# A change to a kernel

A Trainium2 kernel in Tile for eight cores. Each change is traced through the code before it is run; then its result is given, and at the end why.

## The inputs

From the reference program:

~~~python
kernel_name = 'mk_adaln_d1_jaxref_r8_5e3a0b'
~~~

The reference program's inputs, by name, type and shape, before any split over the cores:

~~~text
L0_attn_x: bfloat16 [4, 1024, 128]
L0_attn_W_q: bfloat16 [128, 128]
L0_attn_W_k: bfloat16 [128, 128]
L0_attn_W_v: bfloat16 [128, 128]
L0_attn_W_o: bfloat16 [128, 128]
L0_ffn_sg: bfloat16 [352, 128]
L0_ffn_su: bfloat16 [352, 128]
L0_ffn_sd: bfloat16 [128, 352]
L0_ffn_rg: bfloat16 [7, 352, 128]
L0_ffn_ru: bfloat16 [7, 352, 128]
L0_ffn_rd: bfloat16 [7, 128, 352]
L0_ffn_wr: bfloat16 [7, 128]
L0_ffn_rb: bfloat16 [7]
L0_c: bfloat16 [4, 128]
L0_wmod: bfloat16 [128, 768]
~~~

## The kernel

This version passes the check below.

~~~python
import numpy as np
import ml_dtypes
import concourse.bass as bass
import concourse.tile as tile
from concourse import mybir
BF = mybir.dt.bfloat16
F32 = mybir.dt.float32
I32 = mybir.dt.int32
U32 = mybir.dt.uint32
ALU = mybir.AluOpType
ACT = mybir.ActivationFunctionType
AX = mybir.AxisListType
NT = 22
I_DIM = 352
EPS = 1e-5
def input_shard_spec():
    return {
        "L0_attn_x": (("core_a", "core_b"), None, None),
        "L0_c": (("core_a", "core_b"), None),
    }
def _tables():
    bf = ml_dtypes.bfloat16
    d = 8
    inv = 10000.0 ** (-2.0 * np.arange(4, dtype=np.float64) / d)
    pos = np.arange(1024, dtype=np.float64)
    ang = pos[None, :] * inv[:, None]
    cos = np.cos(ang)
    sin = np.sin(ang)
    ck = np.zeros((128, 1024))
    sk = np.zeros((128, 1024))
    for p in range(128):
        i = (p % 8) // 2
        ck[p] = cos[i]
        sk[p] = -sin[i] if p % 2 == 0 else sin[i]
    tok = np.arange(1792)
    tok = tok // 128 * 128 + tok % 64 * 2 + tok % 128 // 64
    cp_, sp_ = ck[:, tok[:1024]], sk[:, tok[:1024]]
    ktab = np.concatenate([cp_[:, :512], sp_[:, :512], cp_[:, 512:], sp_[:, 512:]], axis=1).astype(bf)
    sc = 1.0 / np.sqrt(8.0)
    qtab = np.zeros((2, 128, 128 + 512 * 2))
    k = np.arange(128)[:, None]
    i = np.arange(64)[None, :]
    j = tok[None, :]
    kk = tok[:128, None]
    mrow = np.zeros((2, 128, 1792))
    for par in range(2):
        mrow[par] = np.where(j <= 2 * k + par + 768, 0.0, -1e30)
        qtab[par, :, 0:64] = np.where(kk <= 2 * i + par, 0.0, -30000.0)
        qtab[par, :, 64:128] = np.where(kk <= 2 * i + par, 1.0, 0.0)
        for g in range(2):
            sl = slice(512 * g + par, 512 * g + 512, 2)
            qtab[par, :, 128 + 512 * g : 384 + 512 * g] = ck[:, sl] * sc
            qtab[par, :, 384 + 512 * g : 640 + 512 * g] = sk[:, sl] * sc
    qtab = qtab.astype(bf)
    cst = np.zeros((128, 128 + 128 + 16 + 8))
    cst[:, 0:128] = np.eye(128)
    for p in range(128):
        cst[p ^ 1, 128 + p] = 1.0
        cst[p, 256 + p // 8] = 1.0
    cst[:, 272:280] = np.arange(8)[None, :]
    return ktab, qtab, cst.astype(bf), mrow.astype(bf)
def kernel(tc, ins, outs):
    nc = tc.nc
    out = outs[0]
    V, S, G, T = nc.vector, nc.scalar, nc.gpsimd, nc.tensor
    ktab_np, qtab_np, cst_np, mrow_np = _tables()
    mrow_d = nc.inline_tensor(mrow_np, name="mrow")
    ktab_d = nc.inline_tensor(ktab_np, name="ktab")
    qtab_d = nc.inline_tensor(qtab_np, name="qtab")
    cst_d = nc.inline_tensor(cst_np, name="cst")
    x_in = ins["L0_attn_x"]
    with (
        tc.sbuf_pool(name="const", bufs=1) as cp,
        tc.sbuf_pool(name="work", bufs=2) as wp,
        tc.sbuf_pool(name="pp", bufs=8) as pp,
        tc.psum_pool(name="acc", bufs=1) as ap,
        tc.psum_pool(name="aux", bufs=1) as xp,
        tc.tile_pool(name="dram", bufs=2, space=bass.MemoryType.DRAM) as dp,
    ):
        NOSYNC = mybir.DependencyInfo(mybir.DependencyClass.NoSync, mybir.DependencyReason.DATA)
        def after(a, b):
            tc.add_manual_dep(a.ins, b.ins.name, NOSYNC, reason="order")
        def aux(shape, dt=F32, name="aux"):
            return xp.tile(shape, dt, tag="aux", name=name)
        zz = cp.tile([128, 288], BF, name="zz")
        V.memset(zz[:], 0.0)
        hp_cm = tc.psum_pool(name="hp", bufs=6)
        hp = hp_cm.__enter__()
        def head(shape, dt=F32, name="head"):
            return hp.tile(shape, dt, tag="hp", name=name)
        wmt = head([128, 512], name="warm")
        def warm(n):
            for _ in range(n):
                T.matmul(wmt[:, 0:256], zz[:, 0:128], zz[:, 0:256], start=True, stop=True)
        with tc.manual_schedule(engines={mybir.EngineType.PE}):
            parp = T.snap(T.partition_id() % 2)
            warm(11)
        xt = cp.tile([128, 2, 2, 2, 128], BF, name="xt")
        xv = x_in[0, :, :].rearrange("(f k p j) d -> f k p j d", f=2, k=2, j=2)
        cst = cp.tile([128, 280], BF, name="cst")
        cT = cp.tile([128, 1], BF, name="cT")
        wmod = cp.tile([128, 768], BF, name="wmod")
        wnat = cp.tile([128, 4, 128], BF, name="wnat")
        ktab = cp.tile([128, 2, 2, 512], BF, name="ktab")
        qtab = cp.tile([128, 1152], BF, name="qtab")
        xq = cp.tile([128, 4, 128], BF, name="xq")
        gT = cp.tile([128, 1, NT * 128], BF, name="gT")
        uT = cp.tile([128, 1, NT * 128], BF, name="uT")
        dnat = cp.tile([128, NT * 128], BF, name="dnat")
        dsc = cp.tile([128, NT * 128], BF, name="dsc")
        dT = cp.tile([128, NT, 128], BF, name="dT")
        usp = cp.tile([128, 12, 128], BF, name="usp")
        wr = cp.tile([16, 128], BF, name="wr")
        rb = cp.tile([128, 8], BF, name="rb")
        epst = cp.tile([128, 1], F32, name="epst")
        V.memset(epst[:], EPS)
        V.memset(wr[:], 0.0)
        V.memset(rb[:], -1e30)
        sp = nc.sync
        S.preload_act_table_set("natural_log_exp_and_others")
        wn = ["L0_attn_W_q", "L0_attn_W_k", "L0_attn_W_v", "L0_attn_W_o"]
        ktv = ktab_d[:, :].rearrange("p (f c t) -> p f c t", f=2, c=2)
        sp.dma_start(out=xt[:, 0], in_=xv[0].rearrange("k p j d -> p k j d"))
        sp.dma_start(out=cT[:], in_=ins["L0_c"][:, :].rearrange("o d -> d o"))
        sp.dma_start(out=cst[:], in_=cst_d[:, :])
        sp.dma_start(out=wnat[:, 1, :], in_=ins[wn[1]][:, :])
        sp.dma_start(out=wmod[:, 0:256], in_=ins["L0_wmod"][:, 0:256])
        sp.dma_start(out=wnat[:, 0, :], in_=ins[wn[0]][:, :])
        sp.dma_start(out=ktab[:, 0, :, :], in_=ktv[:, 0, :, :])
        sp.dma_start(out=wnat[:, 2, :], in_=ins[wn[2]][:, :])
        apar = S.snap(S.partition_id() % 2)
        S.dma_start(out=qtab[:, 0:640], in_=qtab_d[bass.ds(apar, 1), :, 0:640].squeeze(0))
        pid = sp.partition_id()
        par = sp.snap(pid % 2)
        sp.dma_start(out=wmod[:, 256:768], in_=ins["L0_wmod"][:, 256:768])
        sp.dma_start(out=xt[:, 1], in_=xv[1].rearrange("k p j d -> p k j d"))
        sp.dma_start(out=ktab[:, 1, :, :], in_=ktv[:, 1, :, :])
        sp.dma_start(out=qtab[:, 640:1152], in_=qtab_d[bass.ds(par, 1), :, 640:1152].squeeze(0))
        sp.dma_start(out=wnat[:, 3, :], in_=ins[wn[3]][:, :])
        xqv = x_in[0, :, :].rearrange("(b p two) d -> two p b d", two=2, p=128)
        sp.dma_start(out=xq[:], in_=xqv[bass.ds(par, 1), :, :, :].squeeze(0))
        sp.dma_start(out=wr[0:7, :], in_=ins["L0_ffn_wr"][:, :])
        sp.dma_start(out=rb[:, 0:7], in_=ins["L0_ffn_rb"][:].unsqueeze(0).to_broadcast([128, 7]))
        sp.dma_start(out=dnat[:, 0:352], in_=ins["L0_ffn_sd"][:, :])
        sp.dma_start(
            out=dnat[:, 352:2816].rearrange("h (e i) -> h e i", e=7),
            in_=ins["L0_ffn_rd"][:, :, :].rearrange("e h i -> h e i"),
        )
        for t, s_, r_ in ((gT, "L0_ffn_sg", "L0_ffn_rg"), (uT, "L0_ffn_su", "L0_ffn_ru")):
            sp.dma_start_transpose(out=t[:, :, 0:352], in_=ins[s_][:, :])
            sp.dma_start_transpose(out=t[:, :, 352:2816], in_=ins[r_][:, :, :].rearrange("e i h -> (e i) h"))
        ident = cst[:, 0:128]
        perm = cst[:, 128:256]
        hmask = cst[:, 256:272]
        iota8 = cst[:, 272:280]
        mhalf = cp.tile([128, 4], F32, name="mhalf")
        G.memset(mhalf[:], -0.5)
        einv = cp.tile([128, 2], F32, name="einv")
        G.memset(einv[:], float(np.exp(-1.0)))
        hmf = cp.tile([128, 16], F32, name="hmf")
        G.tensor_copy(hmf[:], hmask)
        hmx = cp.tile([128, 16, 256], BF, name="hmx")
        G.tensor_copy(hmx[:], hmask.unsqueeze(2).to_broadcast([128, 16, 256]))
        maskd = qtab[:, 0:64]
        keep = qtab[:, 64:128]
        sg = cp.tile([128, 3], F32, name="sg")
        sc = cp.tile([128, 2], BF, name="sc")
        mod = cp.tile([128, 6], F32, name="mod")
        modc = cp.tile([128, 4], F32, name="modc")
        def mod_part(i0, i1):
            pm = aux([128, 512], name="pm")
            for i in range(i0, i1):
                T.matmul(pm[:, 2 * i : 2 * i + 2], wmod[:, i * 128 : i * 128 + 128], sc[:], start=True, stop=True)
            return pm
        def mod_sum(pm, i0, i1):
            V.tensor_reduce(mod[:, i0:i1], pm[:, 2 * i0 : 2 * i1].rearrange("p (i t) -> p i t", t=2), AX.X, ALU.add)
        pws = [ap.tile([128, 2, 128], BF, tag="acc", name="pw")] + [head([128, 2, 128], BF, name="pw") for _ in range(2)]
        wT = cp.tile([128, 5, 128], BF, name="wT")
        def wtrans(j):
            for i in range(1 if j == 2 else 2):
                T.transpose(pws[j][:, i, :], wnat[:, (1, 0, 2)[j], :], perm if i else ident)
        def wcopy(j):
            n = 1 if j == 2 else 2
            S.activation(wT[:, 2 * j : 2 * j + n, :], pws[j][:, 0:n, :], ACT.Copy)
        hT = cp.tile([128, 1024], BF, name="hT")
        kT = cp.tile([128, 1024], BF, name="kT")
        vau = cp.tile([128, 8, 16, 9], BF, name="vau")
        qm = cp.tile([128, 16, 2, 256], BF, name="qm")
        pz4 = [cp.tile([128, 4, 256], BF, name=f"pz4_{i}") for i in range(3)]
        pz16 = [cp.tile([128, 16, 128], BF, name=f"pz16_{i}") for i in range(2)]
        G.memset(vau[:], 1.0)
        for t in pz4 + pz16:
            G.memset(t[:, :, 0:64], 0.0)
        q3 = [cp.tile([128, 256], BF, name=f"q3_{hf}") for hf in range(2)]
        xh = [cp.tile([128, 4, 128], BF, name=f"xh_{hf}") for hf in range(2)]
        xf = [xt[:, hf].rearrange("p k j d -> p (k j) d") for hf in range(2)]
        mvs = [cp.tile([128, 4, 2], F32, name=f"mv_{hf}") for hf in range(2)]
        rss = [cp.tile([128, 4], F32, name=f"rs_{hf}") for hf in range(2)]
        def stats(hf):
            st = wp.tile([128, 4, 6], F32, name="st")
            for k in range(4):
                V.bn_stats(st[:, k, :], xf[hf][:, k, :])
            for k in range(4):
                V.bn_aggr(mvs[hf][:, k, :], st[:, k, :])
        def xhat(hf, k):
            V.tensor_scalar(xh[hf][:, k, :], xf[hf][:, k, :], mvs[hf][:, k, 0:1], rss[hf][:, k : k + 1], ALU.subtract, ALU.mult)
        def hT_out(hf, k):
            return hT[:, hf * 512 + k * 256 : hf * 512 + k * 256 + 256].rearrange("p (h j t) -> p j h t", h=2, j=2)
        def ptv(a):
            return a.rearrange("p j (h t) -> p j h t", h=2)
        def two(wi, rhs, pa_, pb_):
            T.matmul(pa_, wT[:, wi, :], rhs, start=True, stop=True)
            T.matmul(pb_, wT[:, wi + 1, :], rhs, start=True, stop=True)
        def rope(pa_, pb_, tc_, ts_, dst):
            t1 = wp.tile([128, 256], BF, name="t1")
            t2 = wp.tile([128, 256], BF, name="t2")
            V.tensor_tensor(t1[:], pa_, tc_, ALU.mult)
            V.tensor_tensor(t2[:], pb_, ts_, ALU.mult)
            return V.tensor_tensor(dst, t1[:], t2[:], ALU.add)
        def krhs(hf, k):
            c = hf * 512 + k * 256
            tb = ktab[:, hf, :, k * 256 : k * 256 + 256]
            return hT[:, c : c + 256], tb[:, 0, :], tb[:, 1, :], kT[:, c : c + 256]
        def qrhs(hf):
            o = 128 + 512 * hf
            return hT[:, hf * 512 : hf * 512 + 512].rearrange("p (k j t) -> p k j t", k=4, j=2)[:, :, bass.ds(parp, 1), :].squeeze(2), qtab[:, o : o + 256], qtab[:, o + 256 : o + 512], q3[hf][:]
        def kpart(hf, k):
            pb = aux([128, 2, 256], name="pk")
            r, tc_, ts_, dst = krhs(hf, k)
            two(0, r, pb[:, 0, :], pb[:, 1, :])
            rope(pb[:, 0, :], pb[:, 1, :], tc_, ts_, dst)
        def mask(hf, h, n=1, c=0, w=256):
            if n == 1:
                return V.tensor_scalar(qm[:, h, hf, :], q3[hf][:], hmask[:, h : h + 1], None, ALU.mult)
            return V.tensor_tensor(
                qm[:, h : h + n, hf, c : c + w],
                q3[hf][:, c : c + w].unsqueeze(1).to_broadcast([128, n, w]),
                hmx[:, h : h + n, 0:w],
                ALU.mult,
            )
        def vmm(hf):
            pv = aux([128, 4, 128], name="pv")
            for k in range(4):
                T.matmul(pv[:, k, :], hT[:, hf * 512 + k * 128 : hf * 512 + k * 128 + 128], wT[:, 4, :], start=True, stop=True)
            return vau[:, hf * 4 : hf * 4 + 4, :, 0:8], pv[:].rearrange("p k (h d) -> p k h d", d=8)
        def front0():
            stats(0)
            S.activation(sg[:, 0:1], cT[:], ACT.Exp, scale=-1.0)
            S.activation(sg[:, 1:2], sg[:, 0:1], ACT.Ln, bias=1.0)
            S.activation(sg[:, 2:3], sg[:, 1:2], ACT.Exp, scale=-1.0)
            V.tensor_tensor(sg[:, 0:1], sg[:, 2:3], cT[:], ALU.mult)
            V.tensor_copy(sc[:, 0:1], sg[:, 0:1])
            V.tensor_tensor(sc[:, 1:2], sg[:, 0:1], sc[:, 0:1], ALU.subtract)
            rr = wp.tile([128, 4], F32, name="rr")
            S.activation(rr[:], mvs[0][:, :, 1], ACT.Ln, bias=epst[:, 0:1])
            S.activation(rss[0][:], rr[:], ACT.Exp, scale=-0.5)
            wtrans(0)
            pm = mod_part(0, 2)
            mr = wp.tile([128, 1], F32, name="mr")
            V.scalar_tensor_tensor(mr[:], mvs[0][:, 3, 0:1], -1.0, rss[0][:, 3:4], ALU.mult, ALU.mult)
            S.activation(xh[0][:, 3, :], xf[0][:, 3, :], ACT.Identity, scale=rss[0][:, 3:4], bias=mr[:])
            wcopy(0)
            pts = [head([128, 2, 128], BF, name="pt")[:] for _ in range(2)]
            xhat(0, 0)
            mod_sum(pm, 0, 2)
            xhat(0, 1)
            V.tensor_scalar(modc[:, 0:1], mod[:, 1:2], 1.0, None, ALU.add)
            xhat(0, 2)
            for k in range(4):
                T.transpose(pts[k // 2][:, k % 2, :], xh[0][:, k, :], ident)
                if k == 1:
                    wtrans(1)
                    wcopy(1)
            V.tensor_scalar(hT_out(0, 0), ptv(pts[0]), modc[:, 0:1], mod[:, 0:1], ALU.mult, ALU.add)
            S.activation(hT_out(0, 1), ptv(pts[1]), ACT.Identity, scale=modc[:, 0:1], bias=mod[:, 0:1])
            warm(3)
            pk = [head([128, 256], name="pk")[:] for _ in range(4)]
            kr, kc, ks, kd = krhs(0, 0)
            two(0, kr, pk[0], pk[1])
            warm(1)
            qr, qc, qs, qd = qrhs(0)
            two(2, qr, pk[2], pk[3])
            t = [wp.tile([128, 256], BF, name=f"hr{i}", bufs=1) for i in range(4)]
            V.tensor_tensor(t[0][:], pk[0], kc, ALU.mult)
            wtrans(2)
            S.activation(t[1][:], pk[1], ACT.Copy)
            S.activation(t[3][:], pk[3], ACT.Copy)
            wcopy(2)
            dst, src = vmm(0)
            V.tensor_tensor(t[2][:], pk[2], qc, ALU.mult)
            V.tensor_tensor(t[1][:], t[1][:], ks, ALU.mult)
            V.tensor_tensor(t[3][:], t[3][:], qs, ALU.mult)
            V.tensor_tensor(kd, t[0][:], t[1][:], ALU.add)
            V.tensor_tensor(qd, t[2][:], t[3][:], ALU.add)
            S.activation(qm[:, 3, 0, :], q3[0][:], ACT.Copy, scale=hmf[:, 3:4])
            S.activation(dst, src, ACT.Copy)
            warm(4)
            for h in range(3):
                mask(0, h)
            for h in (4, 8, 12):
                mask(0, h, 4)
        def front1():
            stats(1)
            rr = wp.tile([128, 4], F32, name="rr")
            V.tensor_scalar_add(rr[:], mvs[1][:, :, 1], EPS)
            G.tensor_tensor(rss[1][:], rr[:], mhalf[:], ALU.pow)
            yield
            for k in range(4):
                xhat(1, k)
            yield
            ptb = aux([128, 4, 128], BF, name="pt")
            for k in range(4):
                T.transpose(ptb[:, k, :], xh[1][:, k, :], ident)
            for k in range(2):
                V.tensor_scalar(hT_out(1, k), ptv(ptb[:, 2 * k : 2 * k + 2, :]), modc[:, 0:1], mod[:, 0:1], ALU.mult, ALU.add)
            yield
            pb = aux([128, 2, 256], name="pk")
            r, tc_, ts_, dst = qrhs(1)
            two(2, r, pb[:, 0, :], pb[:, 1, :])
            rope(pb[:, 0, :], pb[:, 1, :], tc_, ts_, dst)
            yield
            for h in (0, 8):
                mask(1, h, 8, 0, 128)
            yield
            kpart(1, 0)
            yield
            dst, src = vmm(1)
            V.tensor_copy(dst, src)
            yield
            for h in (0, 8):
                mask(1, h, 8, 128, 128)
                yield
        cnt = {"z4": 0, "z16": 0}
        last_exp = [None]
        jobs = []
        for seg, (Q0, W, kts) in enumerate(((0, 256, (0, 1, 3, 2)), (256, 128, (0, 1, 2, 4, 5, 3)), (384, 128, (0, 1, 2, 3, 6, 7, 4, 5)))):
            for kt in kts:
                w = W - max(0, 64 * kt - Q0)
                nh = 2 * (512 // w)
                for h0 in range(0, 16, nh):
                    jobs.append((seg, Q0, W, kt, h0, nh, w))
        first = {seg: min(i for i, j in enumerate(jobs) if j[0] == seg) for seg in range(3)}
        accs = {}
        def post(ji):
            seg, Q0, W, kt, h0, nh, w = jobs[ji]
            return 64 * kt >= Q0 and (seg > 0 or w == 64)
        def score(ji):
            seg, Q0, W, kt, h0, nh, w = jobs[ji]
            nb = nh // 2
            g, qo = Q0 // 256, Q0 % 256
            scp = big([128, 2, 512], name="scp")
            diag = 64 * kt >= Q0 and not post(ji)
            bias = []
            for a in range(2 if diag else 0):
                bias.append(T.matmul(
                    scp[:, a, 0 : nb * w].rearrange("p (b c) -> p b c", b=nb)[:, :, 0:64],
                    ident,
                    maskd.unsqueeze(1).to_broadcast([128, nb, 64]),
                    start=True, stop=False, skip_group_check=True,
                ))
            for i in range(nh):
                mm = T.matmul(
                    scp[:, i // nb, (i % nb) * w : (i % nb) * w + w],
                    kT[:, kt * 128 : kt * 128 + 128],
                    qm[:, h0 + i, g, qo + W - w : qo + W],
                    start=not diag, stop=True, skip_group_check=diag,
                )
                if diag:
                    after(mm, bias[i // nb])
            return scp
        def expo(ji, scp):
            seg, Q0, W, kt, h0, nh, w = jobs[ji]
            nb = nh // 2
            odd = (W - w) % 128 == 64
            pad = 64 if odd else 0
            if odd:
                if nh == 4:
                    P = pz4[cnt["z4"] % 3]
                    cnt["z4"] += 1
                else:
                    P = pz16[cnt["z16"] % 2]
                    cnt["z16"] += 1
            else:
                P = pp.tile([128, nh, w], BF, tag="P", name="P")
            last_exp[0] = S.activation(
                P[:, :, pad : pad + w].rearrange("p (a b) c -> p a b c", a=2),
                scp[:, :, 0 : nb * w].rearrange("p a (b c) -> p a b c", b=nb),
                ACT.Exp,
            )
            return P
        def mask_post(ji, P):
            if post(ji):
                seg, Q0, W, kt, h0, nh, w = jobs[ji]
                pad = 64 if (W - w) % 128 == 64 else 0
                pd = P[:, :, pad : pad + 64]
                V.tensor_tensor(pd, pd, keep.unsqueeze(1).to_broadcast([128, nh, 64]), ALU.mult)
        def pv(ji, P):
            seg, Q0, W, kt, h0, nh, w = jobs[ji]
            nblk = W // 128
            if ji == first[seg]:
                accs[seg] = [ap.tile([128, 512], F32, tag="acc", name="acc"), None]
            acc, z0 = accs[seg]
            cb = (W - w) // 128 * 128
            for i in range(nh):
                for b in range(cb // 128, nblk):
                    a0 = b * 144 + (h0 + i) * 9
                    mm = T.matmul(
                        acc[:, a0 : a0 + 9],
                        P[:, i, 128 * b - cb : 128 * b - cb + 128],
                        vau[:, kt, h0 + i, :],
                        start=z0 is None, stop=False, skip_group_check=True,
                    )
                    if z0 is None:
                        accs[seg][1] = z0 = mm
                    else:
                        after(mm, z0)
        def attention(hooks):
            N = len(jobs)
            sc = {0: score(0), 1: score(1)}
            Ps = {}
            for ji in range(N + 1):
                if ji < N:
                    Ps[ji] = expo(ji, sc.pop(ji))
                    if ji + 2 < N:
                        sc[ji + 2] = score(ji + 2)
                for jo in sorted(Ps):
                    if jo <= ji - 1 - (2 * post(jo) or jo == first[jobs[jo][0]]) or (jo < ji and ji == N) or (jo < ji and jobs[ji][0] != jobs[jo][0]):
                        pv(jo, Ps.pop(jo))
                for h in hooks.get(ji, ()):
                    h()
                if ji < N:
                    mask_post(ji, Ps[ji])
        wrT = cp.tile([128, 8], F32, name="wrT")
        woT = cp.tile([128, 1, 128], BF, name="woT")
        identf = cp.tile([128, 128], F32, name="identf")
        wrbs = []
        def late_mod():
            mod_sum(mod_part(2, 6), 2, 6)
            G.tensor_scalar(modc[:, 1:2], mod[:, 4:5], 1.0, None, ALU.add)
            gs = cp.tile([128, 2], F32, name="gs")
            gg = cp.tile([128, 2], F32, name="gg")
            gv = mod[:].rearrange("p (a b) -> p a b", b=3)[:, :, 2]
            G.tensor_scalar(gs[:], gv, 0.0, 2.0, ALU.is_ge, ALU.mult)
            G.tensor_scalar(gs[:], gs[:], -1.0, None, ALU.add)
            G.tensor_tensor(gg[:], gs[:], gv, ALU.mult)
            G.tensor_scalar(gg[:], gg[:], 0.25, None, ALU.max)
            G.tensor_tensor(modc[:, 2:4], gg[:], gs[:], ALU.mult)
            wos = cp.tile([128, 128], BF, name="wos")
            G.tensor_scalar(wos[:], wnat[:, 3, :], modc[:, 2:3], None, ALU.mult)
            sp.dma_start_transpose(out=woT[:], in_=wos[:])
            G.tensor_copy(identf[:], ident)
            wrb = cp.tile([128, 1, 16], BF, name="wrb")
            sp.dma_start_transpose(out=wrb[:], in_=wr[:])
            wrbs.append(wrb)
        def late_u():
            G.memset(usp[:], 0.0)
            for i, (t, o) in enumerate(((2, 96), (5, 64), (8, 32), (13, 96), (16, 64), (19, 32))):
                G.tensor_copy(usp[:, 2 * i, 0:o], uT[:, 0, t * 128 : t * 128 + o])
                G.tensor_copy(usp[:, 2 * i + 1, o:128], uT[:, 0, t * 128 + o : t * 128 + 128])
        def late_d():
            V.tensor_copy(wrT[:], wrbs[0][:, 0, 0:8])
            V.tensor_scalar(dsc[:], dnat[:], modc[:, 3:4], None, ALU.mult)
            sp.dma_start_transpose(out=dT[:], in_=dsc[:])
        res = {}
        x1a = cp.tile([128, 4, 128], F32, name="x1a")
        h2a = cp.tile([128, 4, 128], BF, name="h2a")
        h2wa = cp.tile([128, 7, 4, 128], BF, name="h2wa")
        oa = cp.tile([128, 4, 16, 8], BF, name="oa")
        wall = cp.tile([128, 7, 384], BF, name="wall")
        wstr = cp.tile([128, 6, 512], BF, name="wstr")
        def norm(acc, u0, nb):
            av = acc[:, 0 : nb * 144].rearrange("p (b h e) -> p b h e", b=nb, e=9)
            rec = wp.tile([128, nb, 16], F32, name="rec")
            V.reciprocal(rec[:], av[:, :, :, 8])
            V.tensor_tensor(oa[:, u0 : u0 + nb], av[:, :, :, 0:8], rec[:].unsqueeze(3).to_broadcast([128, nb, 16, 8]), ALU.mult)
        def chain(u0, nb, late=False, dyn=False):
            bs = range(nb)
            us = bass.ds(u0, 1) if dyn else slice(u0, u0 + nb)
            o, x1, h2, h2w, xq_ = oa[:, us], x1a[:, us], h2a[:, us], h2wa[:, :, us], xq[:, us]
            po = aux([128, nb, 128], BF, name="po")
            for b in bs:
                T.transpose(po[:, b, :], o[:, b, :, :].rearrange("p h d -> p (h d)"), ident)
            oT = wp.tile([128, nb, 128], BF, name="oT")
            V.tensor_copy(oT[:], po[:])
            yield
            pa = aux([128, nb, 128], name="pa")
            for b in bs:
                T.matmul(pa[:, b, :], oT[:, b, :], woT[:, 0, :], start=True, stop=True)
            V.tensor_tensor(x1, pa[:], xq_, ALU.add)
            st = wp.tile([128, nb, 6], F32, name="st2")
            mv = wp.tile([128, nb, 2], F32, name="mv2")
            ve = wp.tile([128, nb], F32, name="ve2")
            for b in bs:
                V.bn_stats(st[:, b, :], x1[:, b, :])
            for b in bs:
                V.bn_aggr(mv[:, b, :], st[:, b, :])
            V.tensor_scalar_add(ve[:], mv[:, :, 1], EPS)
            y = wp.tile([128, nb], F32, name="y2")
            G.tensor_tensor(y[:], ve[:], mhalf[:, 0:nb], ALU.pow)
            yield
            xh = wp.tile([128, nb, 128], F32, name="xh2")
            for b in bs:
                V.tensor_scalar(xh[:, b, :], x1[:, b, :], mv[:, b, 0:1], y[:, b : b + 1], ALU.subtract, ALU.mult)
            yield
            p2 = aux([128, nb, 128], F32, name="p2")
            for b in bs:
                T.transpose(p2[:, b, :], xh[:, b, :], identf[:])
            h2f = wp.tile([128, nb, 128], F32, name="h2f")
            V.tensor_scalar(h2f[:], p2[:], modc[:, 1:2], mod[:, 3:4], ALU.mult, ALU.add)
            V.tensor_scalar(h2, p2[:], modc[:, 1:2], mod[:, 3:4], ALU.mult, ALU.add)
            yield
            pl = aux([128, nb, 8], name="pl")
            for b in bs:
                T.matmul(pl[:, b, :], h2f[:, b, :], wrT[:], start=True, stop=True)
            lg = wp.tile([128, nb, 8], F32, name="lg")
            V.tensor_tensor(lg[:], pl[:], rb[:].unsqueeze(1).to_broadcast([128, nb, 8]), ALU.add)
            m8 = wp.tile([128, nb, 8], F32, name="m8")
            i8 = wp.tile([128, nb, 8], U32, name="i8")
            for b in bs:
                V.max(m8[:, b, :], lg[:, b, :])
            dl = wp.tile([128, nb], F32, name="dl")
            V.tensor_tensor(dl[:], m8[:, :, 0], m8[:, :, 1], ALU.subtract)
            th = wp.tile([128, nb], F32, name="th")
            if not late:
                G.tensor_tensor(th[:], einv[:, 0:nb], dl[:], ALU.pow)
            for b in bs:
                V.max_index(i8[:, b, :], m8[:, b, :], lg[:, b, :])
            idf = wp.tile([128, nb, 2], F32, name="idf")
            V.tensor_copy(idf[:], i8[:, :, 0:2])
            yield
            ws = wp.tile([128, nb, 2], F32, name="ws")
            if not late:
                V.tensor_scalar_add(dl[:], th[:], 1.0)
                V.reciprocal(ws[:, :, 0], dl[:])
                V.tensor_tensor(ws[:, :, 1], ws[:, :, 0], th[:], ALU.mult)
            else:
                S.activation(th[:], dl[:], ACT.Tanh, scale=0.5)
                G.tensor_scalar(ws[:, :, 0], th[:], 0.5, 0.5, ALU.mult, ALU.add)
                G.tensor_scalar(ws[:, :, 1], th[:], -0.5, 0.5, ALU.mult, ALU.add)
            wa = wp.tile([128, nb, 8], F32, name="wa")
            wb = wp.tile([128, nb, 8], F32, name="wb")
            wt = wp.tile([128, nb, 8], BF, name="wt")
            E = G if late else V
            for b in bs:
                E.tensor_scalar(wa[:, b, :], iota8, idf[:, b, 0:1], ws[:, b, 0:1], ALU.is_equal, ALU.mult)
                E.tensor_scalar(wb[:, b, :], iota8, idf[:, b, 1:2], ws[:, b, 1:2], ALU.is_equal, ALU.mult)
            E.tensor_tensor(wt[:, :, 1:8], wa[:, :, 0:7], wb[:, :, 0:7], ALU.add)
            if not late:
                E.memset(wt[:, :, 0:1], 1.0)
                yield
                pw = aux([8, nb, 128], BF, name="pwt")
                for b in bs:
                    T.transpose(pw[:, b, :], wt[:, b, :], ident)
                wtT = wp.tile([8, nb * 128], BF, name="wtT")
                V.tensor_copy(wtT[:], pw[:].rearrange("e b t -> e (b t)"))
                dw = dp.tile([8, nb * 128], BF, name="dw")
                sp.dma_start(out=dw[:], in_=wtT[:])
                c0, n = (0, 128) if dyn else (u0 * 128, nb * 128)
                dst = wp.tile([128, 6, 128], BF, name="wtmp", bufs=1) if dyn else wstr
                if not dyn:
                    sp.dma_start(out=wall[:, :, c0 : c0 + n], in_=dw[1:8, :].unsqueeze(0).to_broadcast([128, 7, n]))
                for k, o_ in enumerate((96, 64, 32)):
                    for p0, p1, e in ((0, o_, k), (o_, 128, k + 1)):
                        sp.dma_start(
                            out=dst[p0:p1, k : k + 4 : 3, c0 : c0 + n],
                            in_=dw[e : e + 5 : 4, :].unsqueeze(0).to_broadcast([p1 - p0, 2, n]),
                        )
                if dyn:
                    V.tensor_copy(wstr[:].rearrange("p s (u t) -> p u s t", t=128)[:, us].squeeze(1), dst[:])
                else:
                    yield
                    for e0, e1 in ((0, 1), (1, 3), (3, 5), (5, 7)):
                        if e0 == 3:
                            yield
                        G.tensor_tensor(h2w[:, e0:e1], wall[:, e0:e1, c0 : c0 + n].rearrange("p e (b t) -> p e b t", b=nb), h2.unsqueeze(1).to_broadcast([128, e1 - e0, nb, 128]), ALU.mult)
            for e0 in range(0, 7 if late or dyn else 0, 8 // nb):
                yield
                ne = min(8 // nb, 7 - e0)
                pb = aux([128, 8 // nb, nb, 128], BF, name="pb")
                for e in range(ne):
                    for b in bs:
                        T.transpose(pb[:, e, b, :], wt[:, b, e0 + e + 1 : e0 + e + 2].to_broadcast([128, 128]), ident)
                V.tensor_tensor(
                    h2w[:, e0 : e0 + ne],
                    pb[:, 0:ne],
                    h2.unsqueeze(1).to_broadcast([128, ne, nb, 128]),
                    ALU.mult,
                )
            yield
        straddle = {t: i for i, t in enumerate((2, 5, 8, 13, 16, 19))}
        def up(dst, t, u0, n):
            nb = n // 128
            h2 = h2a[:, u0 : u0 + nb].rearrange("p b t -> p (b t)")
            h2w = h2wa[:, :, u0 : u0 + nb].rearrange("p e b t -> p e (b t)")
            e = t * 128 // I_DIM
            ps = [(e, uT[:, 0, t * 128 : t * 128 + 128])]
            if t in straddle and u0 < 3:
                ps = [(0, ps[0][1])]
            elif t in straddle:
                i = straddle[t]
                ps = [(e, usp[:, 2 * i, :]), (e + 1, usp[:, 2 * i + 1, :])]
            p = None
            for k, (e, w_) in enumerate(ps):
                r = h2 if e == 0 else h2w[:, e - 1, :]
                mm = T.matmul(dst, w_, r, start=(k == 0), stop=(k == len(ps) - 1))
                if p is not None:
                    after(mm, p)
                p = mm
        def gu(ts, u0, cols, ns):
            n = len(ts)
            ps = big([128, 2, n, cols], name="gu")
            h2 = h2a[:, u0 : u0 + cols // 128].rearrange("p b t -> p (b t)")
            for i, t in enumerate(ts):
                T.matmul(ps[:, 0, i, :], gT[:, 0, t * 128 : t * 128 + 128], h2, start=True, stop=True)
            for i, t in enumerate(ts):
                up(ps[:, 1, i, :], t, u0, cols)
            return ps
        def glu(ps, ts, u0, cols, ns, copy):
            n = len(ts)
            sl = wp.tile([128, n, cols], BF, tag="sl", name="sl", bufs=4)
            S.activation(sl[:], ps[:, 0], ACT.Silu)
            if ns:
                s0 = straddle[ts[0]]
                V.tensor_tensor(sl[:, 0:ns], sl[:, 0:ns], wstr[:, s0 : s0 + ns, u0 * 128 : u0 * 128 + cols], ALU.mult)
            hm = wp.tile([128, n, cols], BF, tag="hm", name="hm", bufs=5)
            src = ps[:, 1]
            if copy:
                ub = wp.tile([128, n, cols], BF, tag="ub", name="ub", bufs=3)
                S.activation(ub[:], src, ACT.Copy)
                src = ub[:]
            V.tensor_tensor(hm[:], src, sl[:], ALU.mult)
            return hm
        chunks = [(ts, 0, 256, 2 * (ts[0] in (2, 8, 16))) for ts in ((0,), (1, 3), (2, 5), (4, 6), (7, 9), (8, 13), (10, 11), (12, 14), (16, 19), (15, 17), (18, 20), (21,))]
        chunks += [(ts, 2, 128, ns) for ts, ns in (((0, 1, 3, 4), 0), ((2, 5, 8, 13), 4), ((6, 7, 9, 10), 0), ((16, 19, 11, 12), 2), ((14, 15, 17, 18), 0), ((20, 21), 0))]
        chunks += [(tuple(range(t, min(t + 4, NT))), 3, 128, 0) for t in range(0, NT, 4)]
        copies = {i for i, c in enumerate(chunks) if c[3]} | {4, 7, 10, 14, 17, 19}
        pre = []
        def ffn(hooks):
            acc = ap.tile([128, 512], F32, tag="acc", name="dn")
            z = [None]
            hms = {}
            def down(i):
                ts, u, cols, ns = chunks[i]
                hm = hms.pop(i)
                for k, t in enumerate(ts):
                    for b in range(cols // 128):
                        a0 = (u + b) * 128
                        mm = T.matmul(acc[:, a0 : a0 + 128], hm[:, k, b * 128 : b * 128 + 128], dT[:, t, :], start=z[0] is None, stop=False, skip_group_check=True)
                        if z[0] is None:
                            z[0] = mm
                        else:
                            after(mm, z[0])
                if ts[-1] == NT - 1:
                    w = cols // 128
                    y = wp.tile([128, cols], BF, name=f"y{u}")
                    V.tensor_tensor(y[:], acc[:, u * 128 : u * 128 + cols], x1a[:, u : u + w].rearrange("p b d -> p (b d)"), ALU.add)
                    for b in range(w):
                        send(u + b, y[:, b * 128 : b * 128 + 128])
            for i, (ts, u, cols, ns) in enumerate(chunks):
                hms[i] = glu(pre[i], ts, u, cols, ns, i in copies)
                for h in hooks.get(i, ()):
                    h()
                if len(pre) < len(chunks):
                    pre.append(gu(*chunks[len(pre)]))
                for j in sorted(hms):
                    if j < i or (u < 3 and not ns):
                        down(j)
            down(len(chunks) - 1)
        ov = out[:, :, :].rearrange("b (q p two) d -> q p b two d", q=4, p=128, two=2)
        def send(q, y):
            ev = cp.tile([128, 8, 128], BF, name=f"every{q}")
            with tc.collective(replica_groups=[list(range(8))], shared_outs=[ev[:]], sems=1) as cc:
                (recv,) = cc.sems
                cc.remote_dma_broadcast_einops(ev[:], y, remote_sem=recv, repeat="R p d -> S p R d")
                cc.wait_inc(recv, 16, acquire=[ev[:]])
            nc.sync.dma_start(out=ov[q], in_=ev[:].rearrange("p (b two) d -> p b two d", two=2))
        ENG = {mybir.EngineType.PE, mybir.EngineType.Activation}
        ENG = ENG | {mybir.EngineType.DVE}
        DV = {mybir.EngineType.DVE, mybir.EngineType.Pool}
        m1 = tc.manual_schedule(engines=(ENG - DV) | {mybir.EngineType.Pool})
        m1.__enter__()
        m2 = tc.manual_schedule(engines=ENG | DV)
        m2.__enter__()
        front0()
        f1 = front1()
        def step():
            next(f1, None)
        hp_cm.__exit__(None, None, None)
        sc_pool_cm = tc.psum_pool(name="scp", bufs=3, reuse_waits="tile")
        bp = sc_pool_cm.__enter__()
        def big(shape, dt=F32, name="big"):
            return bp.tile(shape, dt, tag="big", name=name)
        def drain(gen):
            for _ in gen or ():
                pass
        flag = cp.tile([1, 1], I32, name="flag")
        onesf = cp.tile([16, 1], F32, name="onesf")
        G.memset(onesf[:], 1.0)
        sq = cp.tile([128, 1536], BF, name="sq")
        def squares():
            V.tensor_tensor(sq[:, 0:256], q3[0][:], q3[0][:], ALU.mult)
            V.tensor_tensor(sq[:, 256:512], q3[1][:], q3[1][:], ALU.mult)
            V.tensor_tensor(sq[:, 512:1024], kT[:, 0:512], kT[:, 0:512], ALU.mult)
        def squares2():
            V.tensor_tensor(sq[:, 1024:1536], kT[:, 512:1024], kT[:, 512:1024], ALU.mult)
        def guard():
            ps = aux([128, 12, 16], name="ps")
            for i in range(12):
                T.matmul(ps[:, i, :], sq[:, i * 128 : i * 128 + 128], hmask, start=True, stop=True)
            nm = cp.tile([128, 2, 16], F32, name="nmx")
            pv = ps[:].rearrange("p t h -> p h t")
            V.tensor_reduce(nm[:, 0, :], pv[:, :, 0:4], AX.X, ALU.max)
            V.tensor_reduce(nm[:, 1, :], pv[:, :, 4:12], AX.X, ALU.max)
            yield
            pt = aux([16, 2, 128], name="pnt")
            for i in range(2):
                T.transpose(pt[:, i, :], nm[:, i, :], identf[:])
            mq = cp.tile([16, 4], F32, name="mq")
            V.tensor_reduce(mq[:, 0:2], pt[:], AX.X, ALU.max)
            V.tensor_tensor(mq[:, 2:3], mq[:, 0:1], mq[:, 1:2], ALU.mult)
            V.tensor_scalar(mq[:, 3:4], mq[:, 2:3], 75.0 * 75.0, None, ALU.is_le)
            yield
            pc = aux([1, 1], name="pc")
            T.matmul(pc[:], mq[:, 3:4], onesf[:], start=True, stop=True)
            V.tensor_copy(flag[:], pc[:])
        gd = guard()
        def slow():
            bm = wp.tile([128, 1792], BF, name="bm", bufs=1)
            sp.dma_start(out=bm[:], in_=mrow_d[bass.ds(par, 1)].squeeze(0))
            qf = qm[:].rearrange("p h g c -> p (h g c)")
            with tc.For_i(0, 4) as u:
                with tc.For_i(0, 16) as h:
                    off = h * 512 + u * 128
                    ss = wp.tile([128, 1024], F32, name="ss", bufs=1)
                    for c in (0, 512):
                        sc_ = aux([128, 512], name="ssc")
                        T.matmul(sc_[:], qf[:, bass.ds(off, 128)], kT[:, c : c + 512], start=True, stop=True)
                        V.tensor_tensor(ss[:, c : c + 512], sc_[:], bm[:, bass.ds(768 + c - u * 256, 512)], ALU.add)
                    nm = wp.tile([128, 2], F32, name="nm", bufs=1)
                    V.tensor_reduce(nm[:, 0:1], ss[:], AX.X, ALU.max)
                    V.tensor_scalar(nm[:, 1:2], nm[:, 0:1], -1.0, None, ALU.mult)
                    pr = wp.tile([128, 1024], BF, name="pr", bufs=1)
                    S.activation(pr[:], ss[:], ACT.Exp, bias=nm[:, 1:2])
                    pt = aux([128, 1024], BF, name="spt")
                    for c in range(0, 1024, 128):
                        T.transpose(pt[:, c : c + 128], pr[:, c : c + 128], ident)
                    pts = wp.tile([128, 1024], BF, name="pts", bufs=1)
                    V.tensor_copy(pts[:], pt[:])
                    so = aux([128, 9], name="so")
                    for kt in range(8):
                        T.matmul(so[:], pts[:, kt * 128 : kt * 128 + 128], vau[:, kt, bass.ds(h, 1), :].squeeze(1), start=(kt == 0), stop=(kt == 7))
                    V.reciprocal(nm[:, 0:1], so[:, 8:9])
                    V.tensor_scalar(oa[:, bass.ds(u, 1), bass.ds(h, 1), :].rearrange("p a b d -> p (a b d)"), so[:, 0:8], nm[:, 0:1], None, ALU.mult)
                drain(chain(u, 1, dyn=True))
        ch = {}
        def start(seg, u0, nb):
            norm(accs[seg][0], u0, nb)
            if seg < 2:
                ch[seg] = chain(u0, nb)
        def c0():
            next(ch[0], None)
        def c1():
            next(ch[1], None)
        def gs():
            next(gd, None)
        okv = []
        def fpre():
            pre.append(gu(*chunks[len(pre)]))
        def c2():
            next(ch[2], None)
        def load():
            okv.append(nc.values_load(flag[0:1, 0:1]))
        b1, b2, N = first[1], first[2], len(jobs)
        hooks = {
            0: [step],
            1: [lambda: kpart(0, 1)],
            2: [late_mod],
            3: [step],
            4: [step],
            5: [step],
            6: [step],
            7: [step, late_u],
            8: [squares],
            9: [step],
            b1: [lambda: start(0, 0, 2)],
            b1 + 1: [late_d],
            b1 + 2: [c0],
            b1 + 3: [c0, step],
            b1 + 4: [lambda: kpart(1, 1)],
            b1 + 6: [c0, step],
            b1 + 8: [c0],
            b1 + 10: [c0, squares2],
            b2: [lambda: start(1, 2, 1)],
            b2 + 1: [c0],
            b2 + 2: [c1],
            b2 + 3: [c0],
            b2 + 4: [c1],
            b2 + 5: [gs],
            b2 + 6: [c0, c1],
            b2 + 7: [gs],
            b2 + 8: [c1],
            b2 + 10: [gs],
            b2 + 11: [c1],
            b2 + 13: [c1, load, c0, fpre],
            N: [lambda: start(2, 3, 1), c1, fpre, fpre],
        }
        attention(hooks)
        drain(ch[0])
        drain(f1)
        drain(gd)
        m2.__exit__(None, None, None)
        with tc.If(okv[0] < 16):
            slow()
        ch[2] = chain(3, 1, late=True)
        ffn({1: [c2], 3: [c2], 5: [c1, c1], 6: [c2], 7: [c2], 9: [c2], 11: [c2], 13: [c2]})
        drain(ch[1])
        drain(ch[2])
        m1.__exit__(None, None, None)
        sc_pool_cm.__exit__(None, None, None)
~~~

## The check

Each version is built for the chip and then run in the instruction-level simulator with its race detector on. The run must end, and the outputs must be finite and agree with the reference within bounds. A version can fail by a data race, a semaphore race, a deadlock, NaN or inf, wrong values, a read of memory that it has not written, or a refusal by the build. The simulator fills memory that was never written with NaN and refuses most reads of bytes that still belong to an earlier tile. Tile gives a tile its slot at its first write; tiles of one tag take their slots in the order in which the code first writes them, while other ready work may be reordered; a deadlock over slots is found when the kernel is built.

## Change 1, to the kernel above

~~~diff
--- before.py
+++ after.py
@@ -608,7 +608,7 @@
                 p = mm
         def gu(ts, u0, cols, ns):
             n = len(ts)
-            ps = big([128, 2, n, cols], name="gu")
+            ps = (aux if ts == (0,) else big)([128, 2, n, cols], name="gu")
             h2 = h2a[:, u0 : u0 + cols // 128].rearrange("p b t -> p (b t)")
             for i, t in enumerate(ts):
                 T.matmul(ps[:, 0, i, :], gT[:, 0, t * 128 : t * 128 + 128], h2, start=True, stop=True)
@@ -630,11 +630,11 @@
                 src = ub[:]
             V.tensor_tensor(hm[:], src, sl[:], ALU.mult)
             return hm
-        chunks = [(ts, 0, 256, 2 * (ts[0] in (2, 8, 16))) for ts in ((0,), (1, 3), (2, 5), (4, 6), (7, 9), (8, 13), (10, 11), (12, 14), (16, 19), (15, 17), (18, 20), (21,))]
+        chunks = [(ts, 0, 256, 2 * (ts in ((2, 5), (8, 13), (16, 19)))) for ts in ((0,), (1,), (3, 4), (2, 5), (6, 7), (9, 10), (8, 13), (11, 12), (14, 15), (16, 19), (17, 18), (20, 21))]
         chunks += [(ts, 2, 128, ns) for ts, ns in (((0, 1, 3, 4), 0), ((2, 5, 8, 13), 4), ((6, 7, 9, 10), 0), ((16, 19, 11, 12), 2), ((14, 15, 17, 18), 0), ((20, 21), 0))]
         chunks += [(tuple(range(t, min(t + 4, NT))), 3, 128, 0) for t in range(0, NT, 4)]
         copies = {i for i, c in enumerate(chunks) if c[3]} | {4, 7, 10, 14, 17, 19}
-        pre = []
+        pre = {}
         def ffn(hooks):
             acc = ap.tile([128, 512], F32, tag="acc", name="dn")
             z = [None]
@@ -661,7 +661,7 @@
                 for h in hooks.get(i, ()):
                     h()
                 if len(pre) < len(chunks):
-                    pre.append(gu(*chunks[len(pre)]))
+                    fpre(len(pre))
                 for j in sorted(hms):
                     if j < i or (u < 3 and not ns):
                         down(j)
@@ -764,8 +764,8 @@
         def gs():
             next(gd, None)
         okv = []
-        def fpre():
-            pre.append(gu(*chunks[len(pre)]))
+        def fpre(i):
+            pre[i] = gu(*chunks[i])
         def c2():
             next(ch[2], None)
         def load():
@@ -801,8 +801,8 @@
             b2 + 8: [c1],
             b2 + 10: [gs],
             b2 + 11: [c1],
-            b2 + 13: [c1, load, c0, fpre],
-            N: [lambda: start(2, 3, 1), c1, fpre, fpre],
+            b2 + 13: [c1, load, c0, lambda: fpre(1)],
+            N: [lambda: start(2, 3, 1), c1, lambda: fpre(2), lambda: fpre(0), lambda: fpre(3)],
         }
         attention(hooks)
         drain(ch[0])
~~~

### Trace

1. Hunks, in order.
 - `gu`: the tile of any chunk with `ts == (0,)` moves from tag `big` (pool `scp`) to tag `aux` (pool `xp`, `bufs=1`).
 - `chunks`: the first twelve entries are regrouped. `(1,)` stands alone, pairs follow, and the straddle test compares whole tuples.
 - `pre`: a list becomes a dict.
 - `ffn` calls `fpre(len(pre))`.
 - `fpre` takes an index.
 - Hooks: `b2 + 13` prefetches chunk 1. `N` prefetches chunks 2, 0 and 3, so four `gu` tiles are written before `ffn` instead of three.

2. Shape and space. Chunk 0 has n=1 and cols=256, so its tile is [128, 2, 1, 256] F32, which is 512 words or 2 KiB: exactly one bank. `aux` already holds tiles of that size (`pk`, [128, 2, 256]). PSUM stays at 1 bank for `acc`, 1 for `aux` and 3 x 2 for `big`, eight in all. Each matmul writes 256 columns within the bank. The two groups (gate and up) use start and stop in one matmul each, so the second clear of the bits harms nothing. Space is fine.

3. Do the regrouped chunks cover every t once? The list is 0; 1; 3,4; 2,5; 6,7; 9,10; 8,13; 11,12; 14,15; 16,19; 17,18; 20,21, which is 22 values with no repeat. The last chunk ends in 21, so `if ts[-1] == NT - 1` fires at index 11 as before. The straddle set 2, 5, 8, 13, 16, 19 falls in the three tuples with ns=2. `s0 = straddle[ts[0]]` gives 0, 2 and 4, and `wstr[:, s0 : s0 + 2]` matches. No value fault here.

4. Are operands ready for the earlier prefetch? Chunk 1 needs `h2` only (128 // 352 = 0). Chunk 2 is (3, 4) with e = 384 // 352 = 1 and 512 // 352 = 1, so it reads `h2w[:, 0]`. `ch[0]` yields nine times. The `c0` calls are five at b1+2, 3, 6, 8, 10 and four at b2+1, 3, 6, 13, so all `h2w` writes are traced before `N`. Chunk 3, (2, 5) with u0=0, takes the branch `ps = [(0, ps[0][1])]` and reads `h2`. All are written first.

5. Slots of `big`. Segment 2 has kts (0,1,2,3,6,7,4,5): seven with w=128 and two jobs each, and kt 7 with w=64 and one job, so 15 jobs and N = b2+15. At b2+13 every score is already traced, the last at ji = b2+12. Prefetches 1, 2 and 3 take the three slots as the last scores are read by `expo`. At `N` the `expo` of b2+14 is behind them. This closes.

6. In `ffn` at i=0, `len(pre)` is 4, so `fpre(4)` is traced before `glu(pre[1])` although its slot is that of `pre[1]`. Can that be a cycle? `glu(1)` needs ScalarE and VectorE after `gu(1)`, which is complete, and does not need `down(0)` or any PE work queued behind `gu(4)`. PE waits, ScalarE goes on, the slot comes free. At i=1, `c2` puts PE work behind `gu(4)`, but on ScalarE and VectorE `glu(1)` is traced ahead of that hook. No cycle here. `fpre` and `chunks` are bound before `attention` and `ffn` run.

7. Now the `aux` slot, which is single. Who uses `aux` after `fpre(0)` writes it and before its last reader? Within the `N` hook, `c1` comes earlier: it is the seventh `c1` call (b2+2, 4, 6, 8, 11, 13, then N), and its `pwt` is read by `V.tensor_copy(wtT[:], pw[:]...)`. So `gu(0)` gets the slot after that copy. Then `drain(ch[0])` resumes after the final yield and writes nothing. `f1` has had its nine steps (0, 3, 4, 5, 6, 7, 9, b1+3, b1+6), so `drain(f1)` writes nothing. `gd` ended on its third `gs`. None of these asks for `aux`.

8. The next code is `with tc.If(okv[0] < 16): slow()`. Its first PSUM tile is `sc_ = aux([128, 512], name="ssc")`, then `spt`, `so`, and the tiles of `chain(u, 1, dyn=True)`. All have tag `aux`. The readers of `gu(0)` are in `glu(pre[0], ...)`: `S.activation(sl[:], ps[:, 0], ACT.Silu)` and, as 0 is not in `copies`, `V.tensor_tensor(hm[:], src, sl[:], ALU.mult)` on PSUM. Both are traced in `ffn`, after the If. So the one slot is held by `gu(0)` across the block.

9. Could the readers move ahead of the block? `m1` is still open and keeps ScalarE in code order, so the Silu stays behind the If. The If body is scheduled as a discrete unit that nothing outside interleaves with. The multiply also needs `sl`, written by that Silu. Could `ssc` be placed before `gu(0)`? Tiles of a tag are first written in code order, and `gu(0)` was written first. So `ssc` waits for the release of `gu(0)`, that release waits for the Silu, and the Silu waits for the end of the block containing `ssc`.

10. Does it matter that the branch is probably not taken at run time? No: the slots inside the block are allotted when the kernel is built, whatever the flag holds. Before the change the prefetched tiles across the If were all of `big`, a tag `slow` never asks for, and every `aux` tile traced so far had its last read before the If.

11. Later `aux` users (`c2`, `c1` in `ffn`) come after `glu(0)`, so they add nothing.

12. Weighing. The regrouping, the dict and the fourth prefetch are consistent. The slot cycle between `gu(0)` and `slow` is certain on every schedule and is met at build time, before any simulated run. The forecast is a deadlock over the `aux` slot.

Verdict before the run: it deadlocks (chance of passing: 5 in 100).

### Result

The version deadlocked.

~~~text
concourse.bass_interp.DeadlockException: Deadlock detected!
Tile ssc_1397 (needed by I-1369, BassTileConditionalBlock from kernel.py::812) is waiting for a slot of tag 'aux' of pool 'aux' (bufs=1); all of that tag's slots are held by gu_1360.
If the tiles on a line above must be live at the same time, raise bufs= for their tag or give some of them another tag.
Core 0, ins I-1502, InstActivation from kernel.py::621 deadlocked waiting for instruction I-1369, BassTileConditionalBlock from kernel.py::812 to start in instruction I-1502
Core 0, ins I-1504, InstTensorTensor from kernel.py::631 deadlocked waiting for instruction I-1502, InstActivation from kernel.py::621 to complete in instruction I-1504
Core 0, ins I-1506, InstMatmult from kernel.py::614 deadlocked waiting for instruction I-1451, InstTensorScalarPtr from kernel.py::510 to complete in instruction I-1506
Core 0, ins I-1506, InstMatmult from kernel.py::614 deadlocked waiting for instruction I-1369, BassTileConditionalBlock from kernel.py::812 to start in instruction I-1506
Core 0, ins I-1507, InstMatmult from kernel.py::614 deadlocked waiting for instruction I-1451, InstTensorScalarPtr from kernel.py::510 to complete in instruction I-1507
Core 0, ins I-1507, InstMatmult from kernel.py::614 deadlocked waiting for instruction I-1506, InstMatmult from kernel.py::614 to start in instruction I-1507
Core 0, ins I-1508, InstMatmult from kernel.py::605 deadlocked waiting for instruction I-1499, InstTensorTensor from kernel.py::583 to complete in instruction I-1508
Core 0, ins I-1508, InstMatmult from kernel.py::605 deadlocked waiting for instruction I-1506, InstMatmult from kernel.py::614 to start in instruction I-1508
Core 0, ins I-1508, InstMatmult from kernel.py::605 deadlocked waiting for instruction I-1507, InstMatmult from kernel.py::614 to start in instruction I-1508
Core 0, ins I-1509, InstMatmult from kernel.py::605 deadlo
~~~

## Trying a fix

Step 9 found it: ssc_1397, needed by block I-1369, waits for the 'aux' slot held by gu_1360, while the reader I-1502 waits for I-1369. A repair needs a bank untouched by slow(); tag "acc" is free between norm and "dn".

~~~diff
--- before.py
+++ after.py
@@ -609,5 +609,5 @@
         def gu(ts, u0, cols, ns):
             n = len(ts)
-            ps = (aux if ts == (0,) else big)([128, 2, n, cols], name="gu")
+            ps = ap.tile([128, 2, n, cols], F32, tag="acc", name="gu") if ts == (0,) else big([128, 2, n, cols], name="gu")
             h2 = h2a[:, u0 : u0 + cols // 128].rearrange("p b t -> p (b t)")
             for i, t in enumerate(ts):
~~~

Chunk 0 takes 2 KiB, the size of the "acc" slot, after norm's last read of segment 2. slow() asks only for aux tiles, so the block can start. The first write of "dn" is in down(0), which already needs both reads of chunk 0. The total stays at eight banks. The risk left is a group check: the bank's previous accumulation never set stop, and the new matmuls do not skip that check. That weighs little. Chance of passing: 85 in 100.

The patched version passed the check.

The run confirms that `acc` can hold chunk 0's tile across the block and that the group check does not object; the patched version was not run on a chip. The patch cures the fault and keeps all four prefetches. `gu(0)` must now follow the `norm` reads of segment 2, but on `aux` it already did: it waited for the copy out of `pwt`, which `m2` keeps behind those reads on VectorE. "A repair needs a bank untouched by slow()" is too strict: with both reads of chunk 0's tile in front of the `tc.If`, the tile would not be held across the block either. "slow() asks only for aux tiles" is true of PSUM alone: `ss`, `pr` and others come from `wp`.

## Why change 1 failed

By the message and the Tile facts, a conditional block is scheduled whole and needs its slots when the kernel is built, whichever branch runs. Before the change, the PSUM tiles held across the block were of tag `big`, which `slow` never asks for, and every earlier `aux` tile had its last reader in front of the block.

On a chip. The build stops while the instructions are being ordered, so no program exists and nothing reaches a chip.

The trace in hindsight. The forecast was right, by the right cause; steps 8 and 9 decided it.

Step 9 is slightly false: "the Silu waits for the end of the block". The message prints that it waits for the block "to start". The cycle is the same.

Step 11 is false: "Later `aux` users (`c2`, `c1` in `ffn`)". The seventh `c1` call, in hook `N`, makes `pwt`; the two calls left only run Pool multiplies into `h2w`, so `c1` asks for no `aux` there.

The other counts hold on recounting: nine yields of `ch[0]`, 15 jobs in segment 2, 22 values of t. Step 6's account of `fpre(4)` fits the patched version, which keeps that call and passed.

To carry over. When a tile is written before a `tc.If` and read after it, check that the slots its tag has left are enough for all the tiles of that tag that the block uses, even if the branch is never taken.
